# A change to a kernel

A Trainium2 kernel in raw Bass. Each change is traced through the code before it is run; then its result is given, and at the end why.

## The inputs

The reference program's inputs, by name, type and shape:

~~~text
x: float32 [64, 128, 256]
adj: int32 [64, 128, 128]
L0_gnn_Wq: float32 [256, 256]
L0_gnn_bq: float32 [256]
L0_gnn_Wk: float32 [256, 256]
L0_gnn_bk: float32 [256]
L0_gnn_Wv: float32 [256, 256]
L0_gnn_bv: float32 [256]
L0_gnn_Wo: float32 [256, 256]
L0_gnn_bo: float32 [256]
L0_gnn_gamma: float32 [256]
L0_gnn_beta: float32 [256]
L1_gnn_Wq: float32 [256, 256]
L1_gnn_bq: float32 [256]
L1_gnn_Wk: float32 [256, 256]
L1_gnn_bk: float32 [256]
L1_gnn_Wv: float32 [256, 256]
L1_gnn_bv: float32 [256]
L1_gnn_gamma: float32 [256]
L1_gnn_beta: float32 [256]
~~~

## The kernel

This version passes the check below.

~~~python
from contextlib import ExitStack
import numpy as np
import concourse.bass as bass
from concourse import mybir
FP32 = mybir.dt.float32
F32R = mybir.dt.float32r
I32 = mybir.dt.int32
ALU = mybir.AluOpType
ACT = mybir.ActivationFunctionType
B, N, D, H = 64, 128, 256, 8
HD = D // H
G = 4
C = D // 128
T = 2 * N
PAIRS = B // 2
NUM_HOP = 4
ALPHA = 0.1
LN_EPS = 1e-05
SCALE = 1.0 / float(np.sqrt(HD))
MASKED = -1.0e30
BIG = 3.0e38
SPARE = 2
class Pair:
    def __init__(self, i, c):
        self.i, self.c = i, c
    def __add__(self, d):
        return Pair(self.i, self.c + d)
    def __sub__(self, d):
        return Pair(self.i, self.c - d)
    @property
    def parity(self):
        return self.c % 2
    @property
    def half(self):
        return self.i + self.c // 2
    @property
    def number(self):
        return self.i * 2 + self.c
class Count:
    def __init__(self, sem, per):
        self.sem, self.per = sem, per
    def at(self, pair, j=None):
        j = self.per if j is None else j
        return pair.i * (2 * self.per) + self.per * (pair.c + SPARE) + j
class DmaCount:
    def __init__(self, sems, dmas):
        self.sems, self.per = sems, 16 * dmas
    def sem(self, pair):
        return self.sems[pair.parity]
    def at(self, pair):
        return pair.half * self.per + 2 * self.per
def two_layers(nc, x, x_t, adj, w, rows, cols, ident_d, out):
    ctx = ExitStack()
    with ctx:
        def sb(name, shape, dt=FP32):
            return ctx.enter_context(nc.sbuf_tensor(name, shape, dt))
        def bank(name, n=1):
            return ctx.enter_context(nc.psum_tensor(name, [128, 512 * n], FP32))
        owned = {}
        def count(name, per=1, by=None):
            c = Count(ctx.enter_context(nc.semaphore(name)), per)
            owned.setdefault(by, []).append(c)
            return c
        def sem(name):
            return ctx.enter_context(nc.semaphore(name))
        NW = 7
        w_raw = sb("w_raw", [128, NW, C, D])
        w_hi = sb("w_hi", [128, NW, C, D], F32R)
        w_lo = sb("w_lo", [128, NW, C, D], F32R)
        row = sb("row", [128, 7, D])
        col = sb("col", [128, 4, C])
        bq0s = sb("bq0s", [128, C])
        ident = sb("ident", [128, 128])
        mhalf = sb("mhalf", [128, 2])
        BV0, BO0, GA0, BE0, BV1, GA1, BE1 = range(7)
        xt_in = [sb(f"xt_in{i}", [128, C, T]) for i in range(2)]
        x_in = [sb(f"x_in{i}", [128, 2, D]) for i in range(2)]
        adj_in = [sb(f"adj_in{i}", [128, 2, N], I32) for i in range(2)]
        mask = [sb(f"mask{i}", [128, 2, N]) for i in range(2)]
        xh = [sb(f"xh{l}", [128, C, T], F32R) for l in range(2)]
        xl = [sb(f"xl{l}", [128, C, T], F32R) for l in range(2)]
        qT = [sb(f"qT{l}", [128, C, T]) for l in range(2)]
        kT = [sb(f"kT{l}", [128, C, T]) for l in range(2)]
        v = [sb(f"v{l}", [128, 2, D]) for l in range(2)]
        sm = [sb(f"sm{l}", [128, 2, H, N]) for l in range(2)]
        nmax = [sb(f"nmax{l}", [128, 2, H]) for l in range(2)]
        ex = [sb(f"ex{l}", [128, 2, H, N]) for l in range(2)]
        tot = [sb(f"tot{l}", [128, 2, H]) for l in range(2)]
        rec = [sb(f"rec{l}", [128, 2, H]) for l in range(2)]
        pr = [sb(f"pr{l}", [128, 2, H, N]) for l in range(2)]
        pT = [sb(f"pT{l}", [128, 2, H, N]) for l in range(2)]
        bst = [sb(f"bst{l}", [128, 2, 6]) for l in range(2)]
        mv = [sb(f"mv{l}", [128, 2, 2]) for l in range(2)]
        ve = [sb(f"ve{l}", [128, 2]) for l in range(2)]
        rstd = [sb(f"rstd{l}", [128, 2]) for l in range(2)]
        y = [sb(f"y{l}", [128, 2, D]) for l in range(2)]
        yg = [sb(f"yg{l}", [128, 2, D]) for l in range(2)]
        oh = sb("oh", [128, 2 * C, N], F32R)
        ol = sb("ol", [128, 2 * C, N], F32R)
        xb = sb("xb", [128, 2, D])
        x1 = [sb(f"x1_{i}", [128, 2, D]) for i in range(2)]
        z0s = sb("z0s", [128, 2, D])
        zf = sb("zf", [128, 2, D])
        hT = sb("hT", [128, 2, C, N])
        z = sb("z", [128, 2, D])
        o_t = [sb(f"o_t{i}", [128, 2, D]) for i in range(2)]
        psS = bank("psS", 4)
        psT = [bank(f"psT{i}") for i in range(2)]
        psM = [bank(f"psM{i}") for i in range(2)]
        qr = [count(f"q{l}_ready", 1, "pe") for l in range(2)]
        kr = [count(f"k{l}_ready", 1, "pe") for l in range(2)]
        vr = [count(f"v{l}_ready", 1, "pe") for l in range(2)]
        sr = [count(f"s{l}_ready", 1, "pe") for l in range(2)]
        tr = [count(f"pT{l}_ready", 4, "pe") for l in range(2)]
        avr = count("av_ready", 1, "pe")
        wor = count("wo_ready", 1, "pe")
        x1r = count("x1T_ready", 1, "pe")
        hr = count("hopT_ready", NUM_HOP, "pe")
        zr = count("hop_ready", NUM_HOP, "pe")
        q_s = [count(f"q{l}_saved", 1, "act") for l in range(2)]
        exps = [count(f"exp{l}_done", 2, "act") for l in range(2)]
        pT_s = [count(f"pT{l}_saved", 4, "act") for l in range(2)]
        oh_s = count("oh_saved", 1, "act")
        x1h_s = count("x1h_saved", 1, "act")
        hT_s = count("hopT_saved", NUM_HOP, "act")
        k_s = [count(f"k{l}_saved", 1, "dve") for l in range(2)]
        v_s = [count(f"v{l}_saved", 1, "dve") for l in range(2)]
        mx = [count(f"masked{l}_done", 4, "dve") for l in range(2)]
        rec_s = [count(f"rec{l}_done", 2, "dve") for l in range(2)]
        tmp_s = count("rec1_raw_done", 2, "dve")
        xh_s = count("xh_saved", 1, "dve")
        xl_s = count("xl_saved", 1, "dve")
        mask_s = count("mask_done", 1, "dve")
        ol_s = count("ol_saved", 1, "dve")
        y_s = count("y0_saved", 1, "dve")
        bn_s = [count(f"bn{l}_done", 1, "dve") for l in range(2)]
        ag_s = [count(f"aggr{l}_done", 1, "dve") for l in range(2)]
        ve_s = [count(f"var_eps{l}_done", 1, "dve") for l in range(2)]
        yg_s = [count(f"centred{l}_done", 1, "dve") for l in range(2)]
        x1_s = count("x1_done", 1, "dve")
        o_s = count("out_done", 1, "dve")
        x1l_s = count("x1l_saved", 1, "dve")
        z_s = count("hop_saved", 2 * NUM_HOP, "dve")
        xb_s = count("xb_done", 1, "pool")
        pr_s = [count(f"probs{l}_done", 2, "pool") for l in range(2)]
        rstd_s = [count(f"rstd{l}_done", 1, "pool") for l in range(2)]
        z0_s = count("z0s_done", 1, "pool")
        zf_s = count("zf_done", 1, "pool")
        in_s = DmaCount([sem("in_even"), sem("in_odd")], 3)
        st_s = DmaCount([sem("store_even"), sem("store_odd")], 1)
        w_in = [sem(f"w_in{i}") for i in range(NW)]
        c_in = sem("const_in")
        wh_s = sem("w_hi_done")
        wl_s = sem("w_lo_done")
        bq_s = sem("bq0s_done")
        mh_s = sem("mhalf_done")
        own = sem("own_instruction")
        block = ctx.enter_context(nc.Block())
        def credit(eng, who):
            for c in owned[who]:
                eng.sem_inc(c.sem, c.per * SPARE)
        def pipeline(eng, step, peel=0):
            step(Pair(0, -1), False, False, True)
            step(Pair(0, 0), False, True, True)
            turns = (PAIRS - 2) // 2 - peel
            with eng.Fori(0, turns) as i:
                for u in range(2):
                    step(Pair(i, 1 + u), True, True, True)
            for t in range(1 + 2 * turns, PAIRS - 1):
                step(Pair(0, t), True, True, True)
            step(Pair(0, PAIRS - 1), True, True, False)
            step(Pair(0, PAIRS), True, False, False)
        def both(row_i):
            return row[:, row_i:row_i + 1, :].broadcast_to([128, 2, D])
        @block.sync
        def _(sp):
            for s in st_s.sems:
                sp.sem_inc(s, 16)
            for s in in_s.sems:
                sp.sem_inc(s, in_s.per)
            def load(p):
                sp.wait_ge(xl_s.sem, xl_s.at(p - 2))
                sp.wait_ge(xb_s.sem, xb_s.at(p - 2))
                sp.wait_ge(mask_s.sem, mask_s.at(p - 2))
                i = p.parity
                sp.dma_start(xt_in[i][:, :, :], x_t[bass.ds(p.number, 1)].rearrange("a p c t -> (a p) c t")
                             ).then_inc(in_s.sem(p), 16)
                sp.dma_start(adj_in[i][:, :, :], adj[bass.ds(p.number * 2, 2)].rearrange("b n m -> n b m")
                             ).then_inc(in_s.sem(p), 16)
                sp.dma_start(x_in[i][:, :, :], x[bass.ds(p.number * 2, 2)].rearrange("b n d -> n b d")
                             ).then_inc(in_s.sem(p), 16)
            load(Pair(0, 0))
            for i in range(NW):
                if i == 3:
                    sp.dma_start(col[:, :, :], cols).then_inc(c_in, 16)
                    sp.dma_start(row[:, :, :], rows.partition_broadcast(128)).then_inc(c_in, 16)
                    sp.dma_start(ident[:, :], ident_d).then_inc(c_in, 16)
                sp.dma_start(w_raw[:, i, :, :], w[i].rearrange("(c p) o -> p c o", p=128)).then_inc(w_in[i], 16)
            load(Pair(0, 1))
            def step(t, layer1, finish0, start0):
                if start0 and not (isinstance(t.i, int) and (t.c < 0 or t.c + 2 >= PAIRS)):
                    load(t + 2)
                if layer1:
                    p = t - 1
                    sp.wait_ge(o_s.sem, o_s.at(p))
                    sp.dma_start(out[bass.ds(p.number * 2, 2)].rearrange("b n d -> n b d"), o_t[p.parity][:, :, :]
                                 ).then_inc(st_s.sem(p), 16)
            pipeline(sp, step, peel=1)
            for p in (Pair(0, PAIRS - 2), Pair(0, PAIRS - 1)):
                sp.wait_ge(st_s.sem(p), st_s.at(p))
        @block.tensor
        def _(pe):
            credit(pe, "pe")
            parts = ((0, 0), (1, 0), (0, 1))
            def project_T(l, wi, c, dst, done):
                x_p, w_p = (xh[l], xl[l]), (w_hi, w_lo)
                for n, (a, e) in enumerate(parts):
                    for kc in range(C):
                        last = nc.tensor.matmul(dst[:, c * T:(c + 1) * T], w_p[e][:, wi, kc, c * 128:(c + 1) * 128],
                                                x_p[a][:, kc, :], start=(n == 0 and kc == 0),
                                                stop=(n == 2 and kc == C - 1))
                if c == C - 1:
                    last.then_inc(done.sem, 1)
            def project(x_p, b, wi, dst, done):
                w_p = (w_hi, w_lo)
                for n, (a, e) in enumerate(parts):
                    for kc in range(C):
                        last = nc.tensor.matmul(dst[:, b * D:(b + 1) * D], x_p[a](kc), w_p[e][:, wi, kc, :],
                                                start=(n == 0 and kc == 0), stop=(n == 2 and kc == C - 1))
                if b:
                    last.then_inc(done.sem, 1)
            def values(l, b, dst):
                project([lambda kc, m=m: m[:, kc, b * N:(b + 1) * N] for m in (xh[l], xl[l])], b,
                        (2, 6)[l], dst, vr[l])
            def scores(l, b, c):
                for g in range(G):
                    r = slice(32 * g, 32 * g + 32)
                    o = 512 * g + (b * C + c) * N
                    last = nc.tensor.matmul(psS[:, o:o + N], qT[l][r, c, b * N:(b + 1) * N],
                                            kT[l][r, c, b * N:(b + 1) * N], start=True, stop=True)
                if b and c == C - 1:
                    last.then_inc(sr[l].sem, 1)
            def turn_probs(l, p, b):
                pe.wait_ge(pr_s[l].sem, pr_s[l].at(p, b + 1))
                for c in range(C):
                    if b:
                        pe.wait_ge(pT_s[l].sem, pT_s[l].at(p, c + 1))
                    for g in range(G):
                        last = nc.tensor.transpose(psT[c][:, g * N:(g + 1) * N], pr[l][:, b, G * c + g, :], ident[:, :])
                    last.then_inc(tr[l].sem, 1)
            def spread(l, b, src, dst, done):
                for c in range(C):
                    for g in range(G):
                        h, o = G * c + g, (b * C + c) * N
                        last = nc.tensor.matmul(dst[32 * g:32 * g + 32, o:o + N],
                                                src[:, b, h * HD:(h + 1) * HD], pT[l][:, b, h, :],
                                                start=True, stop=True)
                if b:
                    last.then_inc(done.sem, 1)
            def hop(p, j):
                for b in range(2):
                    if j:
                        pe.wait_ge(z_s.sem, z_s.at(p, 2 * j - 1 + b))
                    spread(1, b, z if j else v[1], psT[0], hr)
            def turn_hop(p, j):
                pe.wait_ge(hT_s.sem, hT_s.at(p, j + 1))
                for b in range(2):
                    for c in range(C):
                        o = b * D + c * 128
                        last = nc.tensor.transpose(psT[1][:, o:o + 128], hT[:, b, c, :], ident[:, :])
                last.then_inc(zr.sem, 1)
            def step(t, layer1, finish0, start0):
                p, n = t - 1, t + 1
                if finish0:
                    pe.wait_ge(z_s.sem, z_s.at(p - 1))
                    turn_probs(0, t, 0)
                if start0:
                    if isinstance(t.i, int) and t.c < 0:
                        pe.wait_ge(wh_s, 3)
                        pe.wait_ge(wl_s, 3)
                    pe.wait_ge(xl_s.sem, xl_s.at(n))
                    pe.wait_ge(v_s[1].sem, v_s[1].at(p))
                    project_T(0, 0, 0, psM[1], qr[0])
                if finish0:
                    turn_probs(0, t, 1)
                if start0:
                    project_T(0, 0, 1, psM[1], qr[0])
                if finish0:
                    pe.wait_ge(v_s[0].sem, v_s[0].at(t))
                    pe.wait_ge(k_s[1].sem, k_s[1].at(p))
                    pe.wait_ge(pT_s[0].sem, pT_s[0].at(t))
                    for b in range(2):
                        spread(0, b, v[0], psM[0], avr)
                if start0:
                    pe.wait_ge(q_s[0].sem, q_s[0].at(n))
                    project_T(0, 1, 0, psM[1], kr[0])
                    project_T(0, 1, 1, psM[1], kr[0])
                if finish0 and isinstance(t.i, int) and t.c == 0:
                    pe.wait_ge(wh_s, NW)
                    pe.wait_ge(wl_s, NW)
                if finish0:
                    pe.wait_ge(ol_s.sem, ol_s.at(t))
                    for b in range(2):
                        project([lambda c, m=m: m[:, b * C + c, :] for m in (oh, ol)], b, 3, psM[0], wor)
                if start0:
                    pe.wait_ge(k_s[0].sem, k_s[0].at(n))
                    pe.wait_ge(mx[1].sem, mx[1].at(p))
                    scores(0, 0, 0)
                    values(0, 0, psM[1])
                    scores(0, 0, 1)
                    values(0, 1, psM[1])
                if layer1:
                    if finish0:
                        pe.wait_ge(pT_s[0].sem, pT_s[0].at(t))
                    turn_probs(1, p, 0)
                if start0:
                    scores(0, 1, 0)
                if layer1:
                    turn_probs(1, p, 1)
                if start0:
                    scores(0, 1, 1)
                if finish0:
                    pe.wait_ge(x1_s.sem, x1_s.at(t))
                    for kc in range(C):
                        for b in range(2):
                            o = kc * T + b * N
                            last = nc.tensor.transpose(psM[0][:, o:o + N], x1[t.parity][:, b, kc * 128:(kc + 1) * 128],
                                                       ident[:, :])
                    last.then_inc(x1r.sem, 1)
                if layer1:
                    pe.wait_ge(pT_s[1].sem, pT_s[1].at(p))
                    hop(p, 0)
                if finish0:
                    pe.wait_ge(x1l_s.sem, x1l_s.at(t))
                    if start0:
                        pe.wait_ge(v_s[0].sem, v_s[0].at(n))
                    project_T(1, 4, 0, psM[1], qr[1])
                if layer1:
                    turn_hop(p, 0)
                if finish0:
                    project_T(1, 4, 1, psM[1], qr[1])
                if layer1:
                    hop(p, 1)
                if finish0:
                    project_T(1, 5, 0, psM[0], kr[1])
                if layer1:
                    turn_hop(p, 1)
                if finish0:
                    project_T(1, 5, 1, psM[0], kr[1])
                if layer1:
                    hop(p, 2)
                if finish0:
                    pe.wait_ge(q_s[1].sem, q_s[1].at(t))
                    values(1, 0, psM[1])
                if layer1:
                    turn_hop(p, 2)
                if finish0:
                    pe.wait_ge(k_s[1].sem, k_s[1].at(t))
                    if start0:
                        pe.wait_ge(mx[0].sem, mx[0].at(n))
                    scores(1, 0, 0)
                if layer1:
                    hop(p, 3)
                if finish0:
                    scores(1, 0, 1)
                if layer1:
                    turn_hop(p, 3)
                if finish0:
                    values(1, 1, psM[1])
                    scores(1, 1, 0)
                    scores(1, 1, 1)
            pe.wait_ge(c_in, 48)
            pipeline(pe, step)
        @block.scalar
        def _(act):
            credit(act, "act")
            for i in range(NW):
                act.wait_ge(w_in[i], 16)
                nc.scalar.activation(w_hi[:, i, :, :], w_raw[:, i, :, :], ACT.Copy).then_inc(wh_s, 1)
            act.wait_ge(c_in, 48)
            act.wait_ge(bq_s, 1)
            def save_q(l, p, ps):
                act.wait_ge(qr[l].sem, qr[l].at(p))
                act.wait_ge(sr[l].sem, sr[l].at(p - 1))
                for c in range(C):
                    b = bq0s[:, c:c + 1] if l == 0 else col[:, 2, c:c + 1]
                    last = nc.scalar.activation(qT[l][:, c, :], ps[:, c * T:(c + 1) * T], ACT.Identity, bias=b,
                                                scale=SCALE if l == 0 else 1.0)
                last.then_inc(q_s[l].sem, 1)
            def exp_head(l, p, b, h):
                if h == 0:
                    act.wait_ge(pr_s[l].sem, pr_s[l].at(p - 1, b + 1))
                if h % 4 == 0:
                    act.wait_ge(mx[l].sem, mx[l].at(p, 2 * b + h // 4 + 1))
                e = nc.scalar.activation(ex[l][:, b, h, :], sm[l][:, b, h, :], ACT.Exp, scale=-1.0,
                                         bias=nmax[l][:, b, h:h + 1], accum_out=tot[l][:, b, h:h + 1])
                if h == H - 1:
                    e.then_inc(exps[l].sem, 1)
            def save_pT(l, p, b, c):
                act.wait_ge(tr[l].sem, tr[l].at(p, 2 * b + c + 1))
                nc.scalar.activation(pT[l][:, b, G * c:G * c + G, :],
                                     psT[c][:, :].rearrange("p (g n) -> p g n", g=G), ACT.Copy
                                     ).then_inc(pT_s[l].sem, 1)
            def save_hop(p, j):
                act.wait_ge(hr.sem, hr.at(p, j + 1))
                if j:
                    act.wait_ge(zr.sem, zr.at(p, j))
                else:
                    act.wait_ge(zr.sem, zr.at(p - 1))
                nc.scalar.activation(hT[:, :, :, :], psT[0][:, :].rearrange("p (b c n) -> p b c n", b=2, c=C),
                                     ACT.Copy).then_inc(hT_s.sem, 1)
            def step(t, layer1, finish0, start0):
                p, n = t - 1, t + 1
                def some_exps(l, pair, there, first, end):
                    if there:
                        for k in range(first, end):
                            exp_head(l, pair, k // H, k % H)
                if finish0:
                    act.wait_ge(avr.sem, avr.at(t - 1))
                    for b in range(2):
                        for c in range(C):
                            save_pT(0, t, b, c)
                if start0:
                    save_q(0, n, psM[1])
                some_exps(1, p, layer1, 0, 1)
                if finish0:
                    act.wait_ge(avr.sem, avr.at(t))
                    act.wait_ge(wor.sem, wor.at(t - 1))
                    nc.scalar.activation(oh[:, :, :], psM[0][:, :].rearrange("p (a n) -> p a n", n=N), ACT.Copy
                                         ).then_inc(oh_s.sem, 1)
                some_exps(1, p, layer1, 1, 16)
                if layer1:
                    act.wait_ge(hr.sem, hr.at(p - 1))
                    for b in range(2):
                        for c in range(C):
                            save_pT(1, p, b, c)
                if finish0:
                    act.wait_ge(x1r.sem, x1r.at(t))
                    act.wait_ge(vr[1].sem, vr[1].at(t - 1))
                    nc.scalar.activation(xh[1][:, :, :], psM[0][:, :].rearrange("p (c t) -> p c t", c=C), ACT.Copy
                                         ).then_inc(x1h_s.sem, 1)
                some_exps(0, n, start0, 0, 1)
                if layer1:
                    save_hop(p, 0)
                some_exps(0, n, start0, 1, 7)
                if layer1:
                    save_hop(p, 1)
                if finish0:
                    save_q(1, t, psM[1])
                some_exps(0, n, start0, 7, 11)
                if layer1:
                    save_hop(p, 2)
                some_exps(0, n, start0, 11, 16)
                if layer1:
                    save_hop(p, 3)
            pipeline(act, step)
        @block.vector
        def _(dve):
            credit(dve, "dve")
            dve.wait_ge(c_in, 48)
            nc.vector.tensor_scalar(bq0s[:, :], col[:, 0, :], SCALE, None, ALU.mult).then_inc(bq_s, 1)
            def split_w(i):
                dve.wait_ge(wh_s, i + 1)
                nc.vector.tensor_tensor(w_lo[:, i, :, :], w_raw[:, i, :, :], w_hi[:, i, :, :].bitcast(FP32), ALU.subtract
                                        ).then_inc(wl_s, 1)
            def split_x(p):
                dve.wait_ge(in_s.sem(p), in_s.at(p))
                dve.wait_ge(vr[0].sem, vr[0].at(p - 1))
                nc.vector.tensor_copy(xh[0][:, :, :], xt_in[p.parity][:, :, :]).then_inc(xh_s.sem, 1)
                dve.wait_ge(xh_s.sem, xh_s.at(p))
                nc.vector.tensor_tensor(xl[0][:, :, :], xt_in[p.parity][:, :, :], xh[0][:, :, :].bitcast(FP32),
                                        ALU.subtract).then_inc(xl_s.sem, 1)
            def make_mask(p):
                dve.wait_ge(mx[1].sem, mx[1].at(p - 2))
                nc.vector.tensor_scalar(mask[p.parity][:, :, :], adj_in[p.parity][:, :, :], 0.0, MASKED,
                                        ALU.is_equal, ALU.mult).then_inc(mask_s.sem, 1)
            def save_k(l, p, ps):
                dve.wait_ge(kr[l].sem, kr[l].at(p))
                dve.wait_ge(sr[l].sem, sr[l].at(p - 1))
                for c in range(C):
                    last = nc.vector.tensor_scalar(kT[l][:, c, :], ps[:, c * T:(c + 1) * T],
                                                   col[:, 2 * l + 1, c:c + 1], None, ALU.add)
                last.then_inc(k_s[l].sem, 1)
            def save_v(l, p, ps):
                dve.wait_ge(vr[l].sem, vr[l].at(p))
                if l == 0:
                    dve.wait_ge(avr.sem, avr.at(p - 1))
                else:
                    dve.wait_ge(hr.sem, hr.at(p - 1, 1))
                    dve.wait_ge(z0_s.sem, z0_s.at(p - 1))
                nc.vector.tensor_tensor(v[l][:, :, :], ps[:, :].rearrange("p (b d) -> p b d", b=2),
                                        both(BV1 if l else BV0), ALU.add).then_inc(v_s[l].sem, 1)
            def mask_scores(l, p, b, c):
                if b == 0 and c == 0:
                    dve.wait_ge(sr[l].sem, sr[l].at(p))
                    dve.wait_ge(mask_s.sem, mask_s.at(p))
                    dve.wait_ge(exps[l].sem, exps[l].at(p - 1))
                    dve.sem_inc(own, 1)
                for g in range(G):
                    h, o = G * c + g, 512 * g + (b * C + c) * N
                    last = nc.vector.tensor_tensor_reduce(
                        sm[l][:, b, h, :], psS[:, o:o + N], mask[p.parity][:, b, :], -1.0, BIG,
                        ALU.add, ALU.min, nmax[l][:, b, h:h + 1])
                last.then_inc(mx[l].sem, 1)
            def reciprocals(l, p, b):
                dve.wait_ge(exps[l].sem, exps[l].at(p, b + 1))
                dve.wait_ge(pr_s[l].sem, pr_s[l].at(p - 1, b + 1))
                r = nc.vector.reciprocal(rec[l][:, b, :], tot[l][:, b, :])
                if l:
                    r.then_inc(tmp_s.sem, 1)
                    dve.wait_ge(tmp_s.sem, tmp_s.at(p, b + 1))
                    r = nc.vector.tensor_scalar(rec[l][:, b, :], rec[l][:, b, :], 1.0 - ALPHA, None, ALU.mult)
                r.then_inc(rec_s[l].sem, 1)
            def statistics(l, p):
                for b in range(2):
                    last = nc.vector.bn_stats(bst[l][:, b, :], y[l][:, b, :])
                last.then_inc(bn_s[l].sem, 1)
                dve.wait_ge(bn_s[l].sem, bn_s[l].at(p))
                dve.sem_inc(own, 1)
                for b in range(2):
                    last = nc.vector.bn_aggr(mv[l][:, b, :], bst[l][:, b, :])
                last.then_inc(ag_s[l].sem, 1)
                dve.wait_ge(ag_s[l].sem, ag_s[l].at(p))
                dve.wait_ge(rstd_s[l].sem, rstd_s[l].at(p - 1))
                nc.vector.tensor_scalar(ve[l][:, :], mv[l][:, :, 1], LN_EPS, None, ALU.add).then_inc(ve_s[l].sem, 1)
            def centre(l, p):
                for b in range(2):
                    last = nc.vector.scalar_tensor_tensor(out=yg[l][:, b, :], in0=y[l][:, b, :], scalar=mv[l][:, b, 0:1],
                                                          in1=row[:, GA1 if l else GA0, :], op0=ALU.subtract, op1=ALU.mult)
                last.then_inc(yg_s[l].sem, 1)
            def scale(l, p):
                dve.wait_ge(rstd_s[l].sem, rstd_s[l].at(p))
                dve.wait_ge(yg_s[l].sem, yg_s[l].at(p))
                if l:
                    dve.wait_ge(st_s.sem(p), st_s.at(p - 2))
                    dst, done = o_t[p.parity], o_s
                else:
                    dve.wait_ge(x1r.sem, x1r.at(p - 2))
                    dve.wait_ge(zf_s.sem, zf_s.at(p - 2))
                    dst, done = x1[p.parity], x1_s
                for b in range(2):
                    last = nc.vector.scalar_tensor_tensor(out=dst[:, b, :], in0=yg[l][:, b, :], scalar=rstd[l][:, b:b + 1],
                                                          in1=row[:, BE1 if l else BE0, :], op0=ALU.mult, op1=ALU.add)
                last.then_inc(done.sem, 1)
            def add_hop(p, j):
                dve.wait_ge(zr.sem, zr.at(p, j + 1))
                end = j == NUM_HOP - 1
                for b in range(2):
                    nc.vector.tensor_tensor((y[1] if end else z)[:, b, :], psT[1][:, b * D:(b + 1) * D],
                                            (zf if end else z0s)[:, b, :], ALU.add).then_inc(z_s.sem, 1)
            def step(t, layer1, finish0, start0):
                p, n = t - 1, t + 1
                if layer1:
                    mask_scores(1, p, 1, 0)
                    mask_scores(1, p, 1, 1)
                if finish0:
                    dve.wait_ge(oh_s.sem, oh_s.at(t))
                    dve.wait_ge(wor.sem, wor.at(t - 1))
                    nc.vector.tensor_tensor(ol[:, :, :], psM[0][:, :].rearrange("p (a n) -> p a n", n=N),
                                            oh[:, :, :].bitcast(FP32), ALU.subtract).then_inc(ol_s.sem, 1)
                if start0:
                    save_k(0, n, psM[1])
                if layer1:
                    reciprocals(1, p, 0)
                if finish0:
                    dve.wait_ge(wor.sem, wor.at(t))
                    dve.wait_ge(xb_s.sem, xb_s.at(t))
                    nc.vector.tensor_tensor(y[0][:, :, :], psM[0][:, :].rearrange("p (b d) -> p b d", b=2), xb[:, :, :],
                                            ALU.add).then_inc(y_s.sem, 1)
                    dve.wait_ge(y_s.sem, y_s.at(t))
                    statistics(0, t)
                    centre(0, t)
                if layer1:
                    reciprocals(1, p, 1)
                if finish0:
                    scale(0, t)
                if start0:
                    if not (isinstance(t.i, int) and t.c < 0):
                        make_mask(n)
                    save_v(0, n, psM[1])
                    mask_scores(0, n, 0, 0)
                if finish0:
                    dve.wait_ge(x1h_s.sem, x1h_s.at(t))
                    nc.vector.tensor_tensor(xl[1][:, :, :], psM[0][:, :].rearrange("p (c t) -> p c t", c=C),
                                            xh[1][:, :, :].bitcast(FP32), ALU.subtract).then_inc(x1l_s.sem, 1)
                if start0:
                    mask_scores(0, n, 0, 1)
                if layer1:
                    dve.wait_ge(zf_s.sem, zf_s.at(p))
                    add_hop(p, 0)
                if start0:
                    mask_scores(0, n, 1, 0)
                    mask_scores(0, n, 1, 1)
                if layer1:
                    add_hop(p, 1)
                if start0 and not (isinstance(t.i, int) and t.c + 2 >= PAIRS):
                    split_x(t + 2)
                if finish0:
                    save_k(1, t, psM[0])
                if start0:
                    reciprocals(0, n, 0)
                if layer1:
                    add_hop(p, 2)
                if start0:
                    reciprocals(0, n, 1)
                if layer1:
                    add_hop(p, 3)
                if finish0:
                    save_v(1, t, psM[1])
                if layer1:
                    dve.wait_ge(z_s.sem, z_s.at(p))
                    statistics(1, p)
                if finish0:
                    mask_scores(1, t, 0, 0)
                if layer1:
                    centre(1, p)
                if finish0:
                    mask_scores(1, t, 0, 1)
                if layer1:
                    scale(1, p)
            for i in range(4):
                split_w(i)
            split_x(Pair(0, 0))
            make_mask(Pair(0, 0))
            for i in range(4, NW):
                split_w(i)
            pipeline(dve, step, peel=1)
        @block.gpsimd
        def _(pool):
            credit(pool, "pool")
            nc.gpsimd.memset(mhalf[:, :], -0.5).then_inc(mh_s, 1)
            pool.wait_ge(mh_s, 1)
            pool.wait_ge(c_in, 48)
            def probabilities(l, p, b):
                pool.wait_ge(rec_s[l].sem, rec_s[l].at(p, b + 1))
                pool.wait_ge(tr[l].sem, tr[l].at(p - 1, 2 * b + 2))
                nc.gpsimd.tensor_tensor(pr[l][:, b, :, :], ex[l][:, b, :, :],
                                        rec[l][:, b, :].unsqueeze(2).broadcast_to([128, H, N]), ALU.mult
                                        ).then_inc(pr_s[l].sem, 1)
            def inverse_root(l, p):
                pool.wait_ge(ve_s[l].sem, ve_s[l].at(p))
                pool.wait_ge((o_s if l else x1_s).sem, (o_s if l else x1_s).at(p - 1))
                nc.gpsimd.tensor_tensor(rstd[l][:, :], ve[l][:, :], mhalf[:, :], ALU.pow).then_inc(rstd_s[l].sem, 1)
            def step(t, layer1, finish0, start0):
                p, n = t - 1, t + 1
                if finish0:
                    pool.wait_ge(in_s.sem(t), in_s.at(t))
                    pool.wait_ge(y_s.sem, y_s.at(t - 1))
                    nc.gpsimd.tensor_tensor(xb[:, :, :], x_in[t.parity][:, :, :], both(BO0), ALU.add
                                            ).then_inc(xb_s.sem, 1)
                if layer1:
                    pool.wait_ge(v_s[1].sem, v_s[1].at(p))
                    pool.wait_ge(z_s.sem, z_s.at(p - 1))
                    pool.sem_inc(own, 1)
                    nc.gpsimd.tensor_scalar(z0s[:, :, :], v[1][:, :, :], ALPHA, 0.0, ALU.mult, ALU.add
                                            ).then_inc(z0_s.sem, 1)
                    pool.wait_ge(z0_s.sem, z0_s.at(p))
                    pool.wait_ge(x1_s.sem, x1_s.at(p))
                    nc.gpsimd.tensor_tensor(zf[:, :, :], z0s[:, :, :], x1[p.parity][:, :, :], ALU.add
                                            ).then_inc(zf_s.sem, 1)
                    probabilities(1, p, 0)
                if finish0:
                    inverse_root(0, t)
                if layer1:
                    probabilities(1, p, 1)
                if start0:
                    probabilities(0, n, 0)
                    probabilities(0, n, 1)
                if layer1:
                    inverse_root(1, p)
            pipeline(pool, step)
def kernel(**inputs):
    from concourse import bacc
    from concourse.bass_utils import run_bass_kernel_spmd
    def arr(name):
        return np.ascontiguousarray(inputs[name])
    x = arr("x")
    x_t = np.ascontiguousarray(x.reshape(PAIRS, T, C, 128).transpose(0, 3, 2, 1))
    w = np.stack([arr("L0_gnn_Wq"), arr("L0_gnn_Wk"), arr("L0_gnn_Wv"), arr("L0_gnn_Wo"),
                  arr("L1_gnn_Wq").T, arr("L1_gnn_Wk").T, arr("L1_gnn_Wv").T])
    rows = np.stack([arr(n) for n in ("L0_gnn_bv", "L0_gnn_bo", "L0_gnn_gamma", "L0_gnn_beta",
                                      "L1_gnn_bv", "L1_gnn_gamma", "L1_gnn_beta")])
    cols = np.ascontiguousarray(np.stack([arr(n).reshape(C, 128) for n in (
        "L0_gnn_bq", "L0_gnn_bk", "L1_gnn_bq", "L1_gnn_bk")]).transpose(2, 0, 1))
    ident = np.eye(128, dtype=np.float32)
    arrays = {"in_x": x, "in_x_t": x_t, "in_adj": arr("adj"), "in_w": w, "in_rows": rows, "in_cols": cols,
              "in_ident": ident}
    nc = bacc.Bacc("TRN2", target_bir_lowering=False, num_devices=1)
    aps = [nc.dram_tensor(k, a.shape, mybir.dt.from_np(a.dtype), kind="ExternalInput").ap()
           for k, a in arrays.items()]
    out = nc.dram_tensor("out", (B, N, D), FP32, kind="ExternalOutput").ap()
    two_layers(nc, *aps, out)
    r = run_bass_kernel_spmd(nc, [arrays], core_ids=[0])
    return r.results[0]["out"]
~~~

## The check

Each version is built for the chip and then run in the instruction-level simulator with its race detector on. The run must end, and the outputs must be finite and agree with the reference within bounds. A version can fail by a data race, a semaphore race, a deadlock, NaN or inf, wrong values, a read of memory that it has not written, or a refusal by the build. The simulator fills memory that was never written with NaN and refuses most reads of bytes that still belong to an earlier tile.

## Change 1, to the kernel above

~~~diff
--- before.py
+++ after.py
@@ -107,6 +107,7 @@
         psS = bank("psS", 4)
         psT = [bank(f"psT{i}") for i in range(2)]
         psM = [bank(f"psM{i}") for i in range(2)]
+        turned = [[psM[0], psT[0]], psT]
         qr = [count(f"q{l}_ready", 1, "pe") for l in range(2)]
         kr = [count(f"k{l}_ready", 1, "pe") for l in range(2)]
         vr = [count(f"v{l}_ready", 1, "pe") for l in range(2)]
@@ -240,14 +241,15 @@
                                             kT[l][r, c, b * N:(b + 1) * N], start=True, stop=True)
                 if b and c == C - 1:
                     last.then_inc(sr[l].sem, 1)
-            def turn_probs(l, p, b):
-                pe.wait_ge(pr_s[l].sem, pr_s[l].at(p, b + 1))
-                for c in range(C):
-                    if b:
-                        pe.wait_ge(pT_s[l].sem, pT_s[l].at(p, c + 1))
-                    for g in range(G):
-                        last = nc.tensor.transpose(psT[c][:, g * N:(g + 1) * N], pr[l][:, b, G * c + g, :], ident[:, :])
-                    last.then_inc(tr[l].sem, 1)
+            def turn_probs(l, p, b, c):
+                if c == 0:
+                    pe.wait_ge(pr_s[l].sem, pr_s[l].at(p, b + 1))
+                if b:
+                    pe.wait_ge(pT_s[l].sem, pT_s[l].at(p, c + 1))
+                for g in range(G):
+                    last = nc.tensor.transpose(turned[l][c][:, g * N:(g + 1) * N], pr[l][:, b, G * c + g, :],
+                                               ident[:, :])
+                last.then_inc(tr[l].sem, 1)
             def spread(l, b, src, dst, done):
                 for c in range(C):
                     for g in range(G):
@@ -271,27 +273,29 @@
                 last.then_inc(zr.sem, 1)
             def step(t, layer1, finish0, start0):
                 p, n = t - 1, t + 1
-                if finish0:
-                    pe.wait_ge(z_s.sem, z_s.at(p - 1))
-                    turn_probs(0, t, 0)
+                if start0:
+                    if isinstance(t.i, int) and t.c < 0:
+                        pe.wait_ge(wh_s, 1)
+                        pe.wait_ge(wl_s, 1)
+                    pe.wait_ge(xl_s.sem, xl_s.at(n))
+                    pe.wait_ge(v_s[1].sem, v_s[1].at(p))
+                    project_T(0, 0, 0, psM[1], qr[0])
+                    project_T(0, 0, 1, psM[1], qr[0])
+                if finish0 and isinstance(t.i, int) and t.c == 0:
+                    for b in range(2):
+                        turn_probs(0, t, b, 0)
+                        turn_probs(0, t, b, 1)
+                if finish0:
+                    pe.wait_ge(v_s[0].sem, v_s[0].at(t))
+                    pe.wait_ge(pT_s[0].sem, pT_s[0].at(t))
+                    for b in range(2):
+                        spread(0, b, v[0], psM[0], avr)
                 if start0:
                     if isinstance(t.i, int) and t.c < 0:
                         pe.wait_ge(wh_s, 3)
                         pe.wait_ge(wl_s, 3)
-                    pe.wait_ge(xl_s.sem, xl_s.at(n))
-                    pe.wait_ge(v_s[1].sem, v_s[1].at(p))
-                    project_T(0, 0, 0, psM[1], qr[0])
-                if finish0:
-                    turn_probs(0, t, 1)
-                if start0:
-                    project_T(0, 0, 1, psM[1], qr[0])
-                if finish0:
-                    pe.wait_ge(v_s[0].sem, v_s[0].at(t))
-                    pe.wait_ge(k_s[1].sem, k_s[1].at(p))
-                    pe.wait_ge(pT_s[0].sem, pT_s[0].at(t))
-                    for b in range(2):
-                        spread(0, b, v[0], psM[0], avr)
-                if start0:
+                    pe.wait_ge(z_s.sem, z_s.at(p - 1))
+                    values(0, 0, psT[1])
                     pe.wait_ge(q_s[0].sem, q_s[0].at(n))
                     project_T(0, 1, 0, psM[1], kr[0])
                     project_T(0, 1, 1, psM[1], kr[0])
@@ -306,19 +310,18 @@
                     pe.wait_ge(k_s[0].sem, k_s[0].at(n))
                     pe.wait_ge(mx[1].sem, mx[1].at(p))
                     scores(0, 0, 0)
-                    values(0, 0, psM[1])
+                    values(0, 1, psT[1])
                     scores(0, 0, 1)
-                    values(0, 1, psM[1])
-                if layer1:
-                    if finish0:
-                        pe.wait_ge(pT_s[0].sem, pT_s[0].at(t))
-                    turn_probs(1, p, 0)
+                if layer1:
+                    turn_probs(1, p, 0, 0)
+                    if start0:
+                        pe.wait_ge(v_s[0].sem, v_s[0].at(n))
+                    turn_probs(1, p, 0, 1)
                 if start0:
                     scores(0, 1, 0)
                 if layer1:
-                    turn_probs(1, p, 1)
-                if start0:
-                    scores(0, 1, 1)
+                    turn_probs(1, p, 1, 0)
+                    turn_probs(1, p, 1, 1)
                 if finish0:
                     pe.wait_ge(x1_s.sem, x1_s.at(t))
                     for kc in range(C):
@@ -327,13 +330,13 @@
                             last = nc.tensor.transpose(psM[0][:, o:o + N], x1[t.parity][:, b, kc * 128:(kc + 1) * 128],
                                                        ident[:, :])
                     last.then_inc(x1r.sem, 1)
+                if start0:
+                    scores(0, 1, 1)
                 if layer1:
                     pe.wait_ge(pT_s[1].sem, pT_s[1].at(p))
                     hop(p, 0)
                 if finish0:
                     pe.wait_ge(x1l_s.sem, x1l_s.at(t))
-                    if start0:
-                        pe.wait_ge(v_s[0].sem, v_s[0].at(n))
                     project_T(1, 4, 0, psM[1], qr[1])
                 if layer1:
                     turn_hop(p, 0)
@@ -365,10 +368,17 @@
                     scores(1, 0, 1)
                 if layer1:
                     turn_hop(p, 3)
+                ahead = start0 and not (isinstance(t.i, int) and t.c < 0)
+                if ahead:
+                    turn_probs(0, n, 0, 0)
+                    turn_probs(0, n, 0, 1)
                 if finish0:
                     values(1, 1, psM[1])
                     scores(1, 1, 0)
                     scores(1, 1, 1)
+                if ahead:
+                    turn_probs(0, n, 1, 0)
+                    turn_probs(0, n, 1, 1)
             pe.wait_ge(c_in, 48)
             pipeline(pe, step)
         @block.scalar
@@ -399,7 +409,7 @@
             def save_pT(l, p, b, c):
                 act.wait_ge(tr[l].sem, tr[l].at(p, 2 * b + c + 1))
                 nc.scalar.activation(pT[l][:, b, G * c:G * c + G, :],
-                                     psT[c][:, :].rearrange("p (g n) -> p g n", g=G), ACT.Copy
+                                     turned[l][c][:, :].rearrange("p (g n) -> p g n", g=G), ACT.Copy
                                      ).then_inc(pT_s[l].sem, 1)
             def save_hop(p, j):
                 act.wait_ge(hr.sem, hr.at(p, j + 1))
@@ -415,20 +425,23 @@
                     if there:
                         for k in range(first, end):
                             exp_head(l, pair, k // H, k % H)
-                if finish0:
-                    act.wait_ge(avr.sem, avr.at(t - 1))
+                def save_pT0(pair):
+                    act.wait_ge(avr.sem, avr.at(pair - 1))
                     for b in range(2):
                         for c in range(C):
-                            save_pT(0, t, b, c)
+                            save_pT(0, pair, b, c)
+                some_exps(1, p, layer1, 0, 3)
                 if start0:
                     save_q(0, n, psM[1])
-                some_exps(1, p, layer1, 0, 1)
+                if finish0 and isinstance(t.i, int) and t.c == 0:
+                    save_pT0(t)
+                some_exps(1, p, layer1, 3, 6)
                 if finish0:
                     act.wait_ge(avr.sem, avr.at(t))
                     act.wait_ge(wor.sem, wor.at(t - 1))
                     nc.scalar.activation(oh[:, :, :], psM[0][:, :].rearrange("p (a n) -> p a n", n=N), ACT.Copy
                                          ).then_inc(oh_s.sem, 1)
-                some_exps(1, p, layer1, 1, 16)
+                some_exps(1, p, layer1, 6, 16)
                 if layer1:
                     act.wait_ge(hr.sem, hr.at(p - 1))
                     for b in range(2):
@@ -445,14 +458,17 @@
                 some_exps(0, n, start0, 1, 7)
                 if layer1:
                     save_hop(p, 1)
+                some_exps(0, n, start0, 7, 8)
                 if finish0:
                     save_q(1, t, psM[1])
-                some_exps(0, n, start0, 7, 11)
+                some_exps(0, n, start0, 8, 11)
                 if layer1:
                     save_hop(p, 2)
                 some_exps(0, n, start0, 11, 16)
                 if layer1:
                     save_hop(p, 3)
+                if start0 and not (isinstance(t.i, int) and t.c < 0):
+                    save_pT0(n)
             pipeline(act, step)
         @block.vector
         def _(dve):
@@ -550,9 +566,15 @@
                                             (zf if end else z0s)[:, b, :], ALU.add).then_inc(z_s.sem, 1)
             def step(t, layer1, finish0, start0):
                 p, n = t - 1, t + 1
-                if layer1:
+                far = layer1 and not (isinstance(t.i, int) and t.c == 1)
+                last_step = layer1 and not finish0
+                if layer1:
+                    mask_scores(1, p, 0, 0)
+                    mask_scores(1, p, 0, 1)
                     mask_scores(1, p, 1, 0)
                     mask_scores(1, p, 1, 1)
+                if far:
+                    centre(1, p - 1)
                 if finish0:
                     dve.wait_ge(oh_s.sem, oh_s.at(t))
                     dve.wait_ge(wor.sem, wor.at(t - 1))
@@ -560,6 +582,8 @@
                                             oh[:, :, :].bitcast(FP32), ALU.subtract).then_inc(ol_s.sem, 1)
                 if start0:
                     save_k(0, n, psM[1])
+                if far:
+                    scale(1, p - 1)
                 if layer1:
                     reciprocals(1, p, 0)
                 if finish0:
@@ -569,21 +593,21 @@
                                             ALU.add).then_inc(y_s.sem, 1)
                     dve.wait_ge(y_s.sem, y_s.at(t))
                     statistics(0, t)
+                if layer1:
+                    reciprocals(1, p, 1)
+                if start0:
+                    save_v(0, n, psT[1])
+                if finish0:
                     centre(0, t)
-                if layer1:
-                    reciprocals(1, p, 1)
-                if finish0:
                     scale(0, t)
-                if start0:
-                    if not (isinstance(t.i, int) and t.c < 0):
-                        make_mask(n)
-                    save_v(0, n, psM[1])
-                    mask_scores(0, n, 0, 0)
+                if start0 and not (isinstance(t.i, int) and t.c < 0):
+                    make_mask(n)
                 if finish0:
                     dve.wait_ge(x1h_s.sem, x1h_s.at(t))
                     nc.vector.tensor_tensor(xl[1][:, :, :], psM[0][:, :].rearrange("p (c t) -> p c t", c=C),
                                             xh[1][:, :, :].bitcast(FP32), ALU.subtract).then_inc(x1l_s.sem, 1)
                 if start0:
+                    mask_scores(0, n, 0, 0)
                     mask_scores(0, n, 0, 1)
                 if layer1:
                     dve.wait_ge(zf_s.sem, zf_s.at(p))
@@ -595,10 +619,10 @@
                     add_hop(p, 1)
                 if start0 and not (isinstance(t.i, int) and t.c + 2 >= PAIRS):
                     split_x(t + 2)
+                if start0:
+                    reciprocals(0, n, 0)
                 if finish0:
                     save_k(1, t, psM[0])
-                if start0:
-                    reciprocals(0, n, 0)
                 if layer1:
                     add_hop(p, 2)
                 if start0:
@@ -610,14 +634,9 @@
                 if layer1:
                     dve.wait_ge(z_s.sem, z_s.at(p))
                     statistics(1, p)
-                if finish0:
-                    mask_scores(1, t, 0, 0)
-                if layer1:
-                    centre(1, p)
-                if finish0:
-                    mask_scores(1, t, 0, 1)
-                if layer1:
-                    scale(1, p)
+                    if last_step:
+                        centre(1, p)
+                        scale(1, p)
             for i in range(4):
                 split_w(i)
             split_x(Pair(0, 0))
~~~

### Trace

1. Diff, in order.
 - `turned`: layer 0 probability transposes use psM[0] and psT[0]; layer 1 uses psT[0] and psT[1].
 - `turn_probs` is split by c; the pr_s wait is kept at c == 0.
 - PE step head: q0 first. Layer 0 turns stay here only at t = 0. The k_s[1] wait goes, z_s moves under start0, and values(0,·) target psT[1].
 - PE middle: layer 1 turns are split, a v_s[0] wait sits before c = 1, and scores(0,1,1) moves after the x1 transposes.
 - The v_s[0] wait before `project_T(1, 4, ...)` is removed.
 - PE tail: `ahead` turns for pair n.
 - ACT: save_pT reads `turned`. save_pT0 runs at t = 0 and then at the step tail; exps are regrouped.
 - DVE: `far` and `last_step`. All four layer 1 mask_scores head the step. centre/scale(1, p-1) are deferred by a step. save_v reads psT[1]; some reorderings follow.

2. psM[0] at the PE tail. Does `turn_probs(0, n, 0, 0)` overwrite k1, which save_k(1,t) still reads? PE has already passed `pe.wait_ge(k_s[1].sem, k_s[1].at(t))` before scores(1,0,0). `ahead` needs start0 and t >= 0, where finish0 is always true. That wait closes it. It also covers the k_s[1].at(p) wait removed from the next step's head.

3. psT[0] at the same place holds hop(p,3). turn_hop(p,3) waits for hT_s.at(p,4), which ACT raises after reading that bank. In the next step `pe.wait_ge(pT_s[0].sem, pT_s[0].at(t))` precedes both spread into psM[0] and the layer 1 turns into psT[0]. Both banks are drained first.

4. psT[1]: values(0,0) follows `z_s.at(p - 1)`, so add_hop of the previous step has read it. The layer 1 turn at c = 1 follows v_s[0].at(n). For t = 31 and 32 start0 is false and neither wait exists. Is the bank then unguarded? Pool waits for z_s.at(p-1) before z0s, and only then reaches probabilities(1,p,0), whose pr_s PE awaits. Ordered by that chain.

5. psM[1]: q0, then q_s[0], then k0, then k_s[0].at(n), then q1. With v0 moved to psT[1], the removed v_s[0] wait guarded nothing in psM[1] any more. At t = 31 the v1 read of p is ordered through Pool's `v_s[1].at(p)` wait and pr_s[1]. Two values halves share psT[1]; the Trainium skill's PSUM page says that a first matmul clears written-bits and not data, and the b = 0 group has finished before b = 1 starts. The halves survive.

6. Could the new order form a cycle? PE tail waits for pr_s[0].at(n,1). That needs rec_s[0] from `reciprocals(0, n, 0)`, which needs ACT exps 0 to 7. Those need masks (0,n,0,·) and save_hop(p,1), which needs add_hop(p,0); all of these come earlier on their queues. `some_exps(1, p, layer1, 0, 3)` needs the masks at the DVE step head, which need sr[1].at(p) from the previous PE step. No cycle appears.

7. The deferred DVE work: `far = layer1 and not (isinstance(t.i, int) and t.c == 1)`. Pair -1 does not exist, so far must be false at t = 1. Is t = 1 ever traced with an int i? `pipeline(dve, step, peel=1)` gives turns = (32 - 2)//2 - 1 = 14. The calls are Pair(0,-1), Pair(0,0), then `with eng.Fori(0, turns) as i:` with Pair(i,1) and Pair(i,2), then t = 29 and 30 from range(29, 31), then 31 and 32. The peel is at the end, not the beginning. Pair 1 is therefore only the loop body's first trip, with i the loop variable. The int calls have c = -1, 0, 29, 30, 31, 32; none has c = 1.

8. Loop variable type: the code elsewhere uses `isinstance(t.i, int)` to separate loop calls from Python calls, and `bass.ds(p.number, 1)` takes loop-dependent offsets. With i symbolic, far is true for both body steps. The body is traced once, so no per-trip skip exists.

9. First trip, i = 0, u = 0, t = 1, p = 0: DVE runs the four masks for pair 0, then `centre(1, p - 1)` for pair -1. It has no wait of its own. It reads `y[l][:, b, :]` with l = 1 and `mv[l][:, b, 0:1]`. Who wrote them? y[1] is written only by add_hop with j = 3 under layer1, whose first execution is later in this step. mv[1] is written only by statistics(1,p), at this step's end. t = -1 and 0 have layer1 false. Both operands are never-written SBUF, which the simulator fills with NaN, so yg[1] becomes NaN.

10. Would a wait stop it afterwards? scale(1,-1) waits for rstd_s[1].at(-1) = 1·(−1+2)+1 = 2; the credit is 2, so it passes. yg_s[1] needs 2 and has 2 + 1 from centre. st_s[1] is at pair -3: half = -3//2 = -2, value -32 + 32 = 0. It passes too and writes NaN (rstd[1] is also unwritten at this point unless Pool has run ahead) into o_t[1], raising o_s to 3.

11. Consequence at the store: o_s.at(0) = 2 + 1 = 3, so Sync's store of pair 0 from o_t[0] is released by pair -1's increment, while the true scale(1,0) comes at t = 2. The later write of o_t[0] is unordered with that DMA: scale's `st_s.at(p - 2)` wait is met by credit. The count stays one ahead for all later pairs.

12. End: t = 32 has far and last_step, so centre/scale(1,30) and then (1,31) run; the tail is sound by itself.

13. Weighing: the PSUM moves close. The fault certain on every schedule is centre(1,-1) at t = 1, whose operands nothing has written; the store race and the shifted o_s counts come after it. Since raw SBUF here merely holds NaN, the forecast is that NaN surfaces first, with an unwritten-read report as the nearest alternative name and the store race behind it.

Verdict before the run: it produces NaN or inf (chance of passing: 4 in 100).

### Result

The version read memory that it had not written, or went out of bounds.

~~~text
RuntimeError: Attempt to read data for sbuf tensor y1 (id: 55) accessed memory that's uninitialized
~~~

## Trying a fix

Step 9 found it: tensor y1 in the message is `y[1]`, read by `centre(1, p - 1)` at t = 1 for pair -1. A repair must trace t = 1 as a Python call, so that the printed `far` guard applies; the vector queue therefore peels one leading step.

~~~diff
--- before.py
+++ after.py
@@ -161,12 +161,14 @@
             for c in owned[who]:
                 eng.sem_inc(c.sem, c.per * SPARE)
-        def pipeline(eng, step, peel=0):
+        def pipeline(eng, step, peel=0, lead=0):
             step(Pair(0, -1), False, False, True)
             step(Pair(0, 0), False, True, True)
+            for t in range(1, 1 + lead):
+                step(Pair(0, t), True, True, True)
             turns = (PAIRS - 2) // 2 - peel
             with eng.Fori(0, turns) as i:
                 for u in range(2):
-                    step(Pair(i, 1 + u), True, True, True)
-            for t in range(1 + 2 * turns, PAIRS - 1):
+                    step(Pair(i, 1 + lead + u), True, True, True)
+            for t in range(1 + lead + 2 * turns, PAIRS - 1):
                 step(Pair(0, t), True, True, True)
             step(Pair(0, PAIRS - 1), True, True, False)
@@ -644,5 +646,5 @@
             for i in range(4, NW):
                 split_w(i)
-            pipeline(dve, step, peel=1)
+            pipeline(dve, step, peel=1, lead=1)
         @block.gpsimd
         def _(pool):
~~~

With `lead=1` the vector queue traces t = 1 with an int, so `far` is false there; 14 loop trips cover t = 2 to 29, and t = 30 stays a Python call. `split_x(t + 2)` thus ends at pair 31, and `o_s` counts each pair once. The remaining risk is a PSUM or semaphore fault in the reordered steps that the first error hid; the waits traced through the four banks and the deferred scale appear closed. Chance of passing: 86 in 100.

The patched version passed the check.

The pass confirms the cause: with t = 1 traced as an int call, `far` skips pair -1. It is a cure that keeps the deferral and all bank moves and adds no wait; it was not run on a chip.

"A repair must trace t = 1 as a Python call" is too strong: `centre` and `scale` in pair p's own step also avoid pair -1.

## Why change 1 failed

The deciding rule comes from the check: no read of memory that the version has not written. Before the change, `centre(1, p)` followed `statistics(1, p)` in one step, behind `z_s.at(p)`, so each pair read only its own values.

A chip would be harmed, by the code (not run): scale(1,-1) raises o_s from 2 to 3, so Sync may store o_t[0] before scale(1,0) writes it.

The trace in hindsight. The cause was right, but the predicted first symptom was not: the forecast named NaN, and the run stopped at an unwritten read. Steps 7 to 9 decided it, by counting which c values are traced as ints.

Step 13, "NaN surfaces first", is false: the read itself is refused. Step 9, "so yg[1] becomes NaN", and step 10, "writes NaN", are false for the same reason: the run stops before yg[1] or o_t[1] is written.

Step 10, "unless Pool has run ahead", is false: inverse_root(1,0) waits for ve_s[1].at(0) = 3, the credit is 2, and the third increment comes from statistics(1,0), behind scale(1,-1) on DVE. rstd[1] is certainly unwritten there.

The early store of step 11 is gone from the patched version, which calls scale(1,p) once per pair, for pairs 0 to 31. That version keeps the PE, ACT and DVE moves, so its pass bears out the conclusions of steps 2 to 6 and 12 for the simulator.

To carry over. When work is deferred by one step in a software pipeline, list which steps are traced with int indices and which inside the dynamic loop: with the loop variable symbolic, an `isinstance(..., int)` guard cannot skip the loop's first trip alone. Then evaluate the deferred call there, its operands' writers and whether its waits are met by initial credits.
